# A change to a kernel

A Trainium2 kernel in raw Bass for eight cores. Each change is traced through the code before it is run; then its result is given, and at the end why.

## The inputs

From the reference program:

~~~python
kernel_name = 'mk_conv_preact_d1_conv_nhwc64_936563'
_drawn_inputs = setup_inputs
def setup_inputs(seed: int = 0):
    np.random.seed(seed)
    _w = jnp.asarray
    def _rec_inputs():
        import jax
        import jax.numpy as jnp
        _gk = jax.random.key(seed)
        x = -1.504e-05 + 0.9999 * jax.random.normal(jax.random.fold_in(_gk, 1), (1024, 64, 14, 64), jnp.float32)
        return x
    x = _rec_inputs()
    def _L0_conv_setup():
        import jax, jax.numpy as jnp
        import numpy as np
        EMB = 64
        SEQ = 14
        C = 64
        B = 1024
        LN_EPS = 1e-05
        key = jax.random.key(seed)
        ks = jax.random.split(key, 8)
        s = 1.0 / np.sqrt(EMB)
        return {'x': jax.random.normal(ks[0], (B, C, SEQ, EMB), dtype=jnp.float32), 'w_c': jax.random.normal(ks[1], (SEQ, SEQ), dtype=jnp.float32) * (1.0 / np.sqrt(SEQ)), 'Wq': jax.random.normal(ks[2], (EMB, EMB), dtype=jnp.float32) * s, 'bq': jax.random.normal(ks[3], (EMB,), dtype=jnp.float32) * 0.01, 'Wk': jax.random.normal(ks[4], (EMB, EMB), dtype=jnp.float32) * s, 'bk': jax.random.normal(ks[5], (EMB,), dtype=jnp.float32) * 0.01, 'Wv': jax.random.normal(ks[6], (EMB, EMB), dtype=jnp.float32) * s, 'bv': jax.random.normal(ks[7], (EMB,), dtype=jnp.float32) * 0.01, 'ln_g': jnp.ones((SEQ,), dtype=jnp.float32), 'ln_b': jnp.zeros((SEQ,), dtype=jnp.float32)}
    _L0_conv_all = _L0_conv_setup()
    _L0_conv_in = {k: v for k, v in _L0_conv_all.items() if k in ('w_c', 'Wq', 'bq', 'Wk', 'bk', 'Wv', 'bv', 'ln_g', 'ln_b', )}
    del _L0_conv_all
    return {
        "x": x,
        "L0_conv_w_c": _L0_conv_in["w_c"],
        "L0_conv_Wq": _L0_conv_in["Wq"],
        "L0_conv_bq": _L0_conv_in["bq"],
        "L0_conv_Wk": _L0_conv_in["Wk"],
        "L0_conv_bk": _L0_conv_in["bk"],
        "L0_conv_Wv": _L0_conv_in["Wv"],
        "L0_conv_bv": _L0_conv_in["bv"],
        "L0_conv_ln_g": _L0_conv_in["ln_g"],
        "L0_conv_ln_b": _L0_conv_in["ln_b"],
    }
def setup_inputs(seed=0):
    import zlib
    import numpy as np
    out = dict(_drawn_inputs(seed))
    spreads = {'L0_conv_ln_g': (1.0, 0.6), 'L0_conv_ln_b': (0.0, 2.0)}
    factors = {'L0_conv_bq': 57.636, 'L0_conv_bk': 64.0, 'L0_conv_bv': 5.651}
    for name, (base, spread) in spreads.items():
        noise = np.random.default_rng([zlib.crc32(name.encode()), seed]).standard_normal(out[name].shape)
        drawn = base * np.exp(spread * noise) if base else spread * noise
        out[name] = jnp.asarray(drawn.astype(out[name].dtype))
    for name, factor in factors.items():
        out[name] = (out[name] * factor).astype(out[name].dtype)
    return out
~~~

## The kernel

This version passes the check below. Lines that stand in the diff are not repeated here, as marked.

~~~python
from contextlib import ExitStack
import numpy as np
import concourse.bass as bass
from concourse import mybir
F32 = mybir.dt.float32
ALU = mybir.AluOpType
ACT = mybir.ActivationFunctionType
AX_X = mybir.AxisListType.X
CORES = 8
P = 128
QUAD = 32
PAIR = 2
# ... lines 13 to 39 stand in the diff
        def psum(name, shape):
            return ctx.enter_context(nc.psum_tensor(name, shape, F32))
        def sem(name):
            return ctx.enter_context(nc.semaphore(name))
# ... lines 44 to 50 stand in the diff
        half_all = part["half"].rearrange("p (n s) -> p n s", s=PAIR)
        minus_half = sb("minus_half", [P, GN_PAIRS])
# ... lines 53 to 62 stand in the diff
        gnsq = sb("gnsq", [P, GN_PAIRS])
        gvar = sb("gvar", [P, GN_PAIRS])
# ... lines 65 to 70 stand in the diff
        esum = sb("esum", [P, NB])
        cent = sb("cent", [P, NB, SEQ])
        cg = sb("cg", [P, NB, SEQ])
        sq = sb("sq", [P, NB, SEQ])
        ssum = sb("ssum", [P, NB])
        lve = sb("lve", [P, NB])
        lln = sb("lln", [P, NB])
        lrs0 = sb("lrs0", [P, NB])
        nw = [sb(f"nw{n}", [P, NB]) for n in range(3)]
        lrs = sb("lrs", [P, NB])
        t1 = sb("t1", [P, NB, SEQ])
        t2 = sb("t2", [P, NB, SEQ])
        tmax = sb("tmax", [P, NB])
        t3 = sb("t3", [P, NB, SEQ])
        ex = sb("ex", [P, NB, SEQ])
        den = sb("den", [P, NB])
        rden = sb("rden", [P, NB])
# ... lines 88 to 102 stand in the diff
        weights_mm = sem("weights_mm")
# ... lines 104 to 109 stand in the diff
        gm_mm = sem("gm_mm")
        gneg_ready = sem("gneg_ready")
        gnsq_ready = sem("gnsq_ready")
# ... lines 113 to 125 stand in the diff
        mix_mm = sem("mix_mm")
        esum_ready = sem("esum_ready")
        cent_ready = sem("cent_ready")
        cg_ready = sem("cg_ready")
        sq_ready = sem("sq_ready")
        ssum_ready = sem("ssum_ready")
        lve_ready = sem("lve_ready")
        lln_ready = sem("lln_ready")
        lrs0_ready = sem("lrs0_ready")
        nw_ready = sem("nw_ready")
        lrs_ready = sem("lrs_ready")
        t1_ready = sem("t1_ready")
        t2_ready = sem("t2_ready")
        tmax_ready = sem("tmax_ready")
        t3_ready = sem("t3_ready")
        ex_ready = sem("ex_ready")
        den_ready = sem("den_ready")
        rden_ready = sem("rden_ready")
        rdens_ready = sem("rdens_ready")
        att_ready = sem("att_ready")
        att_t_ready = sem("att_t_ready")
# ... lines 147 to 155 stand in the diff
                eng.wait_ge(semaphore, value)
        def has(q):
            return 0 <= q < NP
        def unit(u):
# ... lines 160 to 186 stand in the diff
        def _(pool):
            nc.gpsimd.memset(minus_half[:], -0.5).then_inc(cleared, 1)
# ... lines 189 to 199 stand in the diff
                k = q % B_SLOTS
                pool.wait_ge(gvar_ready, groups(q))
# ... lines 202 to 209 stand in the diff
                nc.gpsimd.tensor_tensor(t3[:], t2[:], tmax[:].unsqueeze(2).to_broadcast([P, NB, SEQ]),
                                        ALU.subtract).then_inc(t3_ready, 1)
            def centred_times_weight(u):
                pool.wait_ge(cent_ready, u + 1)
                after(pool, t1_ready, u)
                nc.gpsimd.tensor_tensor(cg[:], cent[:], g_all[:], ALU.mult).then_inc(cg_ready, 1)
            def normalise_attention(u):
                pool.wait_ge(rden_ready, u + 1)
                nc.gpsimd.tensor_tensor(rden_s[:], rden[:].unsqueeze(2).to_broadcast([P, NB, PAIR]), half_all,
                                        ALU.mult).then_inc(rdens_ready, 1)
                pool.wait_ge(rdens_ready, u + 1)
                after(pool, att_t_ready, u)
                nc.gpsimd.tensor_tensor(
                    att[:, :, 0:ROWS].rearrange("p n (s k) -> p n s k", s=PAIR),
                    ex[:].unsqueeze(2).to_broadcast([P, NB, PAIR, SEQ]),
                    rden_s[:].unsqueeze(3).to_broadcast([P, NB, PAIR, SEQ]),
                    ALU.mult).then_inc(att_ready, 1)
            def layer_norm(u):
                pool.wait_ge(lrs0_ready, u + 1)
                pool.wait_ge(lve_ready, u + 1)
                nc.gpsimd.tensor_tensor(nw[0][:], lrs0[:], lrs0[:], ALU.mult).then_inc(nw_ready, 1)
                pool.wait_ge(nw_ready, 3 * u + 1)
                nc.gpsimd.tensor_tensor(nw[1][:], nw[0][:], lve[:], ALU.mult).then_inc(nw_ready, 1)
                pool.wait_ge(nw_ready, 3 * u + 2)
                nc.gpsimd.tensor_tensor(nw[2][:], three[:], nw[1][:], ALU.subtract).then_inc(nw_ready, 1)
                pool.wait_ge(nw_ready, 3 * u + 3)
                nc.gpsimd.tensor_tensor(lrs[:], nw[2][:], lrs0[:], ALU.mult).then_inc(lrs_ready, 1)
                pool.wait_ge(cg_ready, u + 1)
                pool.wait_ge(lrs_ready, u + 1)
                nc.gpsimd.tensor_tensor(t1[:], cg[:], lrs[:].unsqueeze(2).to_broadcast([P, NB, SEQ]),
                                        ALU.mult).then_inc(t1_ready, 1)
                pool.wait_ge(t1_ready, u + 1)
                after(pool, t3_ready, u)
                nc.gpsimd.tensor_tensor(t2[:], t1[:], b_all[:], ALU.add).then_inc(t2_ready, 1)
# ... lines 244 to 255 stand in the diff
                    if unit(u):
                        layer_norm(u)
        @block.scalar
        def _(act):
            act.dma_start(const[:], consts).then_inc(const_loaded, DMA)
            nc.scalar.preload_act_table_set("natural_log_exp_and_others")
            act.wait_ge(cleared, CLEARED)
            def energies_out(q):
                act.wait_ge(e_mm, q + 1)
                after(act, mix_mm, (q // UNIT - 2) + 1)
                nc.scalar.activation(en[:, q // UNIT % 2, q % UNIT].rearrange("p n s k -> p (n s k)"),
# ... lines 267 to 288 stand in the diff
                act.wait_ge(aggr_ready, q + 1)
                after(act, gm_mm, groups(q - 2 * GN_PAIRS))
                m, n = q // GN_PAIRS % 2, q % GN_PAIRS
                nc.scalar.activation(mean_sq[:, m, n:n + 1], moments[:, m, n, 0:1],
                                     ACT.Square).then_inc(mean_sq_ready, 1)
            def squares(u):
                act.wait_ge(cent_ready, u + 1)
                after(act, ssum_ready, u)
                nc.scalar.activation(sq[:], cent[:], ACT.Square).then_inc(sq_ready, 1)
            def exponential(u):
                act.wait_ge(t3_ready, u + 1)
                after(act, att_ready, u)
                nc.scalar.activation(ex[:], t3[:], ACT.Exp).then_inc(ex_ready, 1)
            def first_rsqrt(u):
                act.wait_ge(ssum_ready, u + 1)
                nc.scalar.activation(lln[:], ssum[:], ACT.Ln, bias=ln_eps[:, 0:1],
                                     scale=1.0 / SEQ).then_inc(lln_ready, 1)
                after(act, nw_ready, 3 * u)
                nc.scalar.activation(lve[:], ssum[:], ACT.Identity, bias=ln_eps[:, 0:1],
                                     scale=1.0 / SEQ).then_inc(lve_ready, 1)
                act.wait_ge(lln_ready, u + 1)
                after(act, lrs_ready, u)
                nc.scalar.activation(lrs0[:], lln[:], ACT.Exp, scale=-0.5).then_inc(lrs0_ready, 1)
            for q in STEPS:
                u = q // UNIT - 1
                if has(q - 1):
                    energies_out(q - 1)
# ... lines 316 to 343 stand in the diff
                after(dve, mean_sq_ready, q - 2 * GN_PAIRS + 1)
                nc.vector.bn_aggr(moments[:, q // GN_PAIRS % 2, q % GN_PAIRS],
                                  stats[:, q % 2].rearrange("p j t -> p (j t)")).then_inc(aggr_ready, 1)
# ... lines 347 to 353 stand in the diff
                k = q % B_SLOTS
                dve.wait_ge(gneg_ready, groups(q))
                nc.vector.tensor_tensor(gnsq[:], group_moments[:, :, 0], gneg[:, k:k + GN_PAIRS],
                                        ALU.mult).then_inc(gnsq_ready, 1)
            def group_variance(q):
                dve.wait_ge(gnsq_ready, groups(q))
                after(dve, gve_ready, groups(q - GN_PAIRS))
# ... lines 361 to 377 stand in the diff
                nc.vector.reduce_sum(esum[:], mixed, AX_X).then_inc(esum_ready, 1)
            def centre(u):
                dve.wait_ge(esum_ready, u + 1)
                after(dve, cg_ready, u)
                after(dve, sq_ready, u)
                nc.vector.scalar_tensor_tensor(
                    out=cent[:], in0=esum[:].unsqueeze(2).to_broadcast([P, NB, SEQ]), scalar=-1.0 / SEQ,
                    in1=mixed, op0=ALU.mult, op1=ALU.add).then_inc(cent_ready, 1)
            def square_sums(u):
                dve.wait_ge(sq_ready, u + 1)
                after(dve, lrs0_ready, u)
                nc.vector.reduce_sum(ssum[:], sq[:], AX_X).then_inc(ssum_ready, 1)
            def maxima(u):
                dve.wait_ge(t2_ready, u + 1)
                nc.vector.reduce_max(tmax[:], t2[:], AX_X).then_inc(tmax_ready, 1)
            def denominators(u):
                dve.wait_ge(ex_ready, u + 1)
                nc.vector.reduce_sum(den[:], ex[:], AX_X).then_inc(den_ready, 1)
            def reciprocals(u):
                dve.wait_ge(den_ready, u + 1)
                after(dve, rdens_ready, u)
# ... lines 399 to 458 stand in the diff
            for b in range(SETS):
                nc.tensor.matmul(ps_h[batch(b), 0, 0:EMB], part["wq"], part["wk"],
                                 start=True, stop=True).then_inc(weights_mm, 1)
                nc.tensor.matmul(ps_h[batch(b), 0, EMB:EMB + 1], part["wk"], part["bq"],
# ... lines 463 to 511 stand in the diff
                for s in range(PAIR):
                    m = nc.tensor.matmul(mixed, part[f"mix{s}"],
# ... lines 514 to 561 stand in the diff
        layout[name] = (at, rows, n)
        at += n
    return layout, at
def packed(w_c, Wq, bq, Wk, bk, Wv, bv, ln_g, ln_b, nb):
    seq, emb = w_c.shape[0], Wq.shape[0]
    layout, width = const_layout(seq, emb, nb)
    const = np.zeros((P, width), np.float32)
    def put(name, a):
        at, rows, n = layout[name]
        const[0:rows, at:at + n] = a
    row = np.arange(P)
    put("group", np.where(row[:, None] // GN_GROUP == row[None, :] // GN_GROUP, np.float32(1 / GN_GROUP), 0))
    for s in range(PAIR):
        mix = np.zeros((P, P), np.float32)
        for r in range(P // QUAD):
            at = slice(QUAD * r + seq * s, QUAD * r + seq * (s + 1))
# ... lines 578 to 583 stand in the diff
    put("bv", np.tile(bv, SETS)[:, None])
    put("ln_g", np.tile(ln_g, nb)[None, :])
    put("ln_b", np.tile(ln_b, nb)[None, :])
    half = np.stack([(row % QUAD) // seq == s for s in range(PAIR)], 1).astype(np.float32)
    put("half", np.tile(half, nb))
    return const
def kernel(x, L0_conv_w_c, L0_conv_Wq, L0_conv_bq, L0_conv_Wk, L0_conv_bk, L0_conv_Wv, L0_conv_bv,
           L0_conv_ln_g, L0_conv_ln_b):
    import concourse.bacc as bacc
    from concourse.bass_utils import run_bass_kernel_spmd
# ... lines 594 to 607 stand in the diff
    args.append(nc.dram_tensor("out_t", (pairs, P, C * SEQ), F32, kind="ExternalOutput").ap())
    conv_preact_kernel(nc, *args, SEQ, EMB)
    r = run_bass_kernel_spmd(nc, cores, core_ids=list(range(CORES)))
    out = np.stack([r.results[c]["out_t"] for c in range(CORES)])
    return np.ascontiguousarray(
        out.reshape(CORES, pairs, SETS, EMB, C, SEQ).transpose(0, 1, 2, 4, 5, 3)).reshape(B, C, SEQ, EMB)
~~~

## The check

Each version is built for the chip and then run in the instruction-level simulator with its race detector on. The run must end, and the outputs must be finite and agree with the reference within bounds. A version can fail by a data race, a semaphore race, a deadlock, NaN or inf, wrong values, a read of memory that it has not written, or a refusal by the build. The simulator fills memory that was never written with NaN and refuses most reads of bytes that still belong to an earlier tile. The race detector takes semaphore waits and drains, with what follows from them, as order. Queue order serves between TensorE's matmuls and transposes, except in the row-tile case below; on another engine it does not order a compute instruction's write after an earlier compute instruction's read, whatever the distance. It also counts as data races, when nothing orders them, two engines on one PSUM bank and 32-partition quadrant, reads included; two matmuls from different row tiles of one tiling mode into one bank and quadrant; and two Pool instructions in which different Q7 cores both read or both write the same 16 partitions, the cores being counted from each operand's start partition. A wait on an engine's compute instruction covers its earlier compute instructions. Most reads of SBUF or PSUM bytes last written under another tensor's name are refused, padding included.

## Change 1, to the kernel above

~~~diff
--- before.py
+++ after.py
@@ -13,27 +13,33 @@
 SETS = 2
 SIDES = 2
 UNIT = 2
-X_SLOTS = 14
+SIDE_BLOCKS = 8
+FOUR = 64
+X_SLOTS = 16
 V_SLOTS = 8
 W_SLOTS = 4
 RES_SLOTS = 4
 B_SLOTS = 16
-O_LAG = 3 * UNIT
-STATS_LEAD = 4
+BD_SLOTS = 2
+O_LAG = 7
+STATS_LEAD = 5
 GN_PAIRS = 2
 GN_GROUP = 2
 GN_EPS = 1e-5
 LN_EPS = 1e-5
 def conv_preact_kernel(nc, x_t, consts, out_t, SEQ, EMB):
     NP, _, COLS = x_t.shape
-    HALF = COLS // SIDES
+    GROUPS = COLS // FOUR
     ROWS = PAIR * SEQ
-    N = HALF // ROWS
+    DATA = 2 * ROWS
+    HALF = GROUPS // 2 * DATA
+    N = GROUPS
+    BLOCKS = SIDE_BLOCKS
     NB = UNIT * N
     NU = NP // UNIT
     SCALE = float(EMB) ** -0.5
-    assert NP % UNIT == 0 and NP % GN_PAIRS == 0 and X_SLOTS % GN_PAIRS == 0
-    assert SETS * EMB == P and ROWS <= QUAD and HALF <= 512 and N * EMB == 1024 and UNIT * N * SEQ <= 448
+    assert NP % UNIT == 0 and NP % GN_PAIRS == 0 and UNIT == GN_PAIRS and GROUPS == 2 * BLOCKS
+    assert SETS * EMB == P and ROWS <= QUAD and DATA <= FOUR and HALF <= 448 and UNIT * N * SEQ <= 448
     with ExitStack() as ctx:
         def sb(name, shape, dt=F32):
             return ctx.enter_context(nc.sbuf_tensor(name, shape, dt))
@@ -44,7 +50,7 @@
         layout, width = const_layout(SEQ, EMB, NB)
         const = sb("const", [P, width])
         part = {name: const[0:rows, at:at + n] for name, (at, rows, n) in layout.items()}
-        aw = sb("aw", [P, 2 * EMB])
+        aw = sb("aw", [P, P + EMB])
         w_col = sb("w_col", [P, 1])
         g_all = sb("g_all", [P, NB, SEQ])
         b_all = sb("b_all", [P, NB, SEQ])
@@ -53,10 +59,10 @@
         three = sb("three", [P, NB])
         ln_eps = sb("ln_eps", [P, 1])
         xt = sb("xt", [P, X_SLOTS, COLS])
-        res = sb("res", [P, RES_SLOTS, SIDES, HALF])
-        wts = sb("wts", [P, W_SLOTS, 2 * EMB])
-        ht = sb("ht", [P, SIDES, HALF])
-        vs = sb("vs", [P, V_SLOTS, N, EMB])
+        res = sb("res", [P, RES_SLOTS, 2 * HALF])
+        wts = sb("wts", [P, W_SLOTS, P + EMB])
+        hbd = sb("hbd", [P, 2, 2 * GROUPS, SETS, QUAD])
+        vs = sb("vs", [P, V_SLOTS, SETS, BLOCKS, EMB])
         stats = sb("stats", [P, 2, SIDES, 6])
         moments = sb("moments", [P, 2, GN_PAIRS, 2])
         mean_sq = sb("mean_sq", [P, 2, GN_PAIRS])
@@ -65,6 +71,7 @@
         gve = sb("gve", [P, GN_PAIRS])
         gneg = sb("gneg", [P, B_SLOTS])
         gscale = sb("gscale", [P, B_SLOTS])
+        gshift = sb("gshift", [P, B_SLOTS])
         h_bias = sb("h_bias", [P, B_SLOTS])
         o_bias = sb("o_bias", [P, B_SLOTS])
         en = sb("en", [P, 2, UNIT, N, PAIR, SEQ])
@@ -88,15 +95,18 @@
         rden_s = sb("rden_s", [P, NB, PAIR])
         att = sb("att", [P, NB, QUAD])
         att_t = sb("att_t", [P, 2, UNIT, N, QUAD])
+        att_bd = sb("att_bd", [P, BD_SLOTS, UNIT, SETS, 2, BLOCKS, QUAD])
         ps_h = psum("ps_h", [P, SIDES, 512])
-        ps_v = psum("ps_v", [P, N, EMB])
+        ps_v = psum("ps_v", [P, SETS, BLOCKS * EMB])
         ps_e = psum("ps_e", [P, 512])
         ps_m = psum("ps_m", [P, 512])
-        ps_o = psum("ps_o", [P, SIDES, 512])
+        ps_o = psum("ps_o", [P, 2, 512])
         mixed = ps_m[:, 0:NB * SEQ].rearrange("p (n k) -> p n k", k=SEQ)
         at_small = NB * SEQ
         group_moments = ps_m[:, at_small:at_small + 2 * GN_PAIRS].rearrange("p (n t) -> p n t", t=2)
-        bias_sums = ps_m[:, at_small + 2 * GN_PAIRS:at_small + 2 * GN_PAIRS + 2]
+        at_bias = at_small + 2 * GN_PAIRS
+        h_sums = ps_m[:, at_bias:at_bias + GN_PAIRS]
+        o_sums = ps_m[:, at_bias + GN_PAIRS:at_bias + 2 * GN_PAIRS]
         const_loaded = sem("const_loaded")
         cleared = sem("cleared")
         scaled = sem("scaled")
@@ -104,6 +114,7 @@
         weights_done = sem("weights_done")
         xt_loaded = [sem(f"xt_loaded{k}") for k in range(X_SLOTS)]
         stored = [sem(f"stored{k}") for k in range(RES_SLOTS)]
+        att_moved = [sem(f"att_moved{k}") for k in range(BD_SLOTS)]
         bn_ready = sem("bn_ready")
         aggr_ready = sem("aggr_ready")
         mean_sq_ready = sem("mean_sq_ready")
@@ -113,13 +124,14 @@
         gvar_ready = sem("gvar_ready")
         gve_ready = sem("gve_ready")
         gscale_ready = sem("gscale_ready")
+        gshift_ready = sem("gshift_ready")
         wts_ready = sem("wts_ready")
         bias_mm = sem("bias_mm")
         h_bias_ready = sem("h_bias_ready")
         o_bias_ready = sem("o_bias_ready")
         h_mm = sem("h_mm")
         v_mm = sem("v_mm")
-        ht_ready = sem("ht_ready")
+        hbd_ready = sem("hbd_ready")
         vs_ready = sem("vs_ready")
         e_mm = sem("e_mm")
         en_ready = sem("en_ready")
@@ -147,9 +159,9 @@
         o_mm = sem("o_mm")
         res_ready = sem("res_ready")
         DMA = 16
-        CLEARED = 7
-        WEIGHTS = 3
-        TILES = SETS * SIDES
+        CLEARED = 9
+        WEIGHTS = 2 + SETS
+        MOVES = 2 * SETS * 2
         block = ctx.enter_context(nc.Block())
         def after(eng, semaphore, value):
             if value > 0:
@@ -160,27 +172,46 @@
             return 0 <= u < NU
         def fills(q, slots=X_SLOTS):
             return (q // slots + 1) * DMA
+        def moves(u):
+            return (u // BD_SLOTS + 1) * MOVES * DMA
         def groups(q):
             return q // GN_PAIRS + 1
         def columns(q, at=0, n=COLS):
             return xt[:, q % X_SLOTS, at:at + n]
+        def data_columns(q, j):
+            return columns(q, j * COLS // 2, COLS // 2).rearrange("p (g w) -> p g w", w=FOUR)[:, :, 0:DATA]
         def batch(b):
             return slice(EMB * b, EMB * b + EMB)
-        def side(b):
-            return EMB * (SETS - 1 - b)
-        STEPS = range(-STATS_LEAD, NP + O_LAG + 1)
+        STEPS = range(-STATS_LEAD, NP + O_LAG)
         @block.sync
         def _(sp):
             def load(q):
                 sp.dma_start(columns(q), x_t[q]).then_inc(xt_loaded[q % X_SLOTS], DMA)
+            def store(q):
+                k = q % RES_SLOTS
+                sp.wait_ge(res_ready, 2 * (q + 1))
+                sp.dma_start(out_t[q], res[:, k]).then_inc(stored[k], DMA)
+            def move_attention(u):
+                k = u % BD_SLOTS
+                sp.wait_ge(att_t_ready, u + 1)
+                after(sp, o_mm, UNIT * (u - BD_SLOTS + 1))
+                for c in range(2):
+                    for b in range(SETS):
+                        for j in range(2):
+                            rows, to = FOUR * c + QUAD * b, FOUR * c + ROWS * j
+                            sp.dma_start(att_bd[to:to + ROWS, k, :, b, j],
+                                         att_t[rows:rows + ROWS, u % 2, :, BLOCKS * j:BLOCKS * (j + 1)]
+                                         ).then_inc(att_moved[k], DMA)
             for q in range(X_SLOTS):
                 load(q)
-            for o in range(NP):
-                sp.wait_ge(res_ready, o + 1)
-                k = o % RES_SLOTS
-                sp.dma_start(out_t[o], res[:, k].rearrange("p j c -> p (j c)")).then_inc(stored[k], DMA)
-                if has(o + X_SLOTS):
-                    load(o + X_SLOTS)
+            for q in STEPS:
+                o, u = q - O_LAG, (q - STATS_LEAD) // UNIT
+                if has(o):
+                    store(o)
+                    if has(o + X_SLOTS):
+                        load(o + X_SLOTS)
+                if q % UNIT == 1 and unit(u):
+                    move_attention(u)
             for k in range(RES_SLOTS):
                 sp.wait_ge(stored[k], len(range(k, NP, RES_SLOTS)) * DMA)
         @block.gpsimd
@@ -189,11 +220,14 @@
             nc.gpsimd.memset(three[:], 3.0).then_inc(cleared, 1)
             nc.gpsimd.memset(ln_eps[:], LN_EPS).then_inc(cleared, 1)
             nc.gpsimd.memset(att[:], 0.0).then_inc(cleared, 1)
+            nc.gpsimd.memset(aw[:], 0.0).then_inc(cleared, 1)
             pool.wait_ge(const_loaded, DMA)
             nc.gpsimd.tensor_scalar(g_all[:].rearrange("p n k -> p (n k)"), part["ln_g"], SCALE / 2, None,
                                     ALU.mult).then_inc(scaled, 1)
             nc.gpsimd.tensor_scalar(b_all[:].rearrange("p n k -> p (n k)"), part["ln_b"], SCALE, None,
                                     ALU.mult).then_inc(scaled, 1)
+            nc.gpsimd.memset(hbd[:], 0.0).then_inc(cleared, 1)
+            nc.gpsimd.memset(att_bd[:], 0.0).then_inc(cleared, 1)
             pool.wait_ge(scaled, 2)
             pool.wait_ge(cleared, CLEARED)
             def group_scale(q):
@@ -202,8 +236,12 @@
                 after(pool, gscale_ready, groups(q - GN_PAIRS))
                 nc.gpsimd.tensor_scalar(gve[:], gvar[:], 0.0, GN_EPS, ALU.max, ALU.add).then_inc(gve_ready, 1)
                 pool.wait_ge(gve_ready, groups(q))
+                after(pool, o_bias_ready, groups(q - B_SLOTS))
                 nc.gpsimd.tensor_tensor(gscale[:, k:k + GN_PAIRS], gve[:], minus_half[:],
                                         ALU.pow).then_inc(gscale_ready, 1)
+                pool.wait_ge(gscale_ready, groups(q))
+                nc.gpsimd.tensor_tensor(gshift[:, k:k + GN_PAIRS], gneg[:, k:k + GN_PAIRS], gscale[:, k:k + GN_PAIRS],
+                                        ALU.mult).then_inc(gshift_ready, 1)
             def softmax_shift(u):
                 pool.wait_ge(tmax_ready, u + 1)
                 after(pool, ex_ready, u)
@@ -244,12 +282,12 @@
             for q in STEPS:
                 u = q // UNIT - 1
                 if q % UNIT == 0:
+                    if has(q + 2):
+                        group_scale(q + 2)
                     if unit(u - 1):
                         softmax_shift(u - 1)
                     if unit(u):
                         centred_times_weight(u)
-                    if has(q + 2):
-                        group_scale(q + 2)
                 else:
                     if unit(u - 1):
                         normalise_attention(u - 1)
@@ -267,22 +305,27 @@
                                      ps_e[:, 0:HALF], ACT.Copy).then_inc(en_ready, 1)
             def h_out(q):
                 k = q % B_SLOTS
-                act.wait_ge(h_mm, TILES * (q + 1))
-                act.wait_ge(h_bias_ready, q + 1)
-                after(act, e_mm, q)
-                nc.scalar.activation(ht[:], ps_h[:, :, 0:HALF], ACT.Identity, bias=h_bias[:, k:k + 1],
-                                     scale=gscale[:, k:k + 1]).then_inc(ht_ready, 1)
+                act.wait_ge(h_mm, q + 1)
+                act.wait_ge(h_bias_ready, groups(q))
+                after(act, e_mm, q - 1)
+                for b in range(SETS):
+                    nc.scalar.activation(
+                        hbd[batch(b), q % 2, :, b, 0:ROWS].rearrange("p (y h) w -> p y h w", y=SIDES),
+                        ps_h[batch(b), :, 0:HALF].rearrange("p y (h w) -> p y h w", w=ROWS),
+                        ACT.Identity, bias=h_bias[batch(b), k:k + 1],
+                        scale=gscale[batch(b), k:k + 1]).then_inc(hbd_ready, 1)
             def v_out(q):
-                act.wait_ge(v_mm, TILES * (q + 1))
+                act.wait_ge(v_mm, SETS * (q + 1))
                 after(act, o_mm, q - V_SLOTS + 1)
-                nc.scalar.activation(vs[:, q % V_SLOTS], ps_v[:], ACT.Copy).then_inc(vs_ready, 1)
+                nc.scalar.activation(vs[:, q % V_SLOTS].rearrange("p b i e -> p b (i e)"), ps_v[:],
+                                     ACT.Copy).then_inc(vs_ready, 1)
             def scaled_weights(q):
                 k = q % B_SLOTS
                 act.wait_ge(gscale_ready, groups(q))
                 if q == 0:
                     act.wait_ge(weights_done, WEIGHTS)
-                after(act, v_mm, TILES * (q - W_SLOTS + 1))
-                after(act, h_mm, TILES * (q - W_SLOTS + 1))
+                after(act, v_mm, SETS * (q - W_SLOTS + 1))
+                after(act, h_mm, q - W_SLOTS + 1)
                 nc.scalar.activation(wts[:, q % W_SLOTS], aw[:], ACT.Copy,
                                      scale=gscale[:, k:k + 1]).then_inc(wts_ready, 1)
             def squared_mean(q):
@@ -316,28 +359,27 @@
                 if q % UNIT == 1 and unit(u):
                     first_rsqrt(u)
                 if has(q):
-                    h_out(q)
                     v_out(q)
-                if q % UNIT == 0:
-                    if unit(u):
-                        squares(u)
-                    if unit(u - 1):
-                        exponential(u - 1)
+                if q % UNIT == 0 and unit(u - 1):
+                    exponential(u - 1)
                 if has(q + 2):
                     scaled_weights(q + 2)
+                if q % UNIT == 0 and unit(u):
+                    squares(u)
+                if has(q + 1):
+                    h_out(q + 1)
                 if has(q + STATS_LEAD):
                     squared_mean(q + STATS_LEAD)
         @block.vector
         def _(dve):
-            nc.vector.memset(ps_e[:], 0.0).then_inc(cleared, 1)
             nc.vector.memset(ps_m[:], 0.0).then_inc(cleared, 1)
-            nc.vector.memset(ps_v[:], 0.0).then_inc(cleared, 1)
+            nc.vector.memset(ps_o[:], 0.0).then_inc(cleared, 1)
             def statistics(q, j):
                 k = q % X_SLOTS
                 if j == 0:
                     dve.wait_ge(xt_loaded[k], fills(q))
                     after(dve, aggr_ready, q - 1)
-                nc.vector.bn_stats(stats[:, q % 2, j], columns(q, HALF * j, HALF)).then_inc(bn_ready, 1)
+                nc.vector.bn_stats(stats[:, q % 2, j], data_columns(q, j)).then_inc(bn_ready, 1)
             def channel_variance(q):
                 dve.wait_ge(bn_ready, SIDES * (q + 1))
                 after(dve, gm_mm, groups(q - 2 * GN_PAIRS))
@@ -347,7 +389,7 @@
             def group_negated(q):
                 k = q % B_SLOTS
                 dve.wait_ge(gm_mm, groups(q))
-                after(dve, bias_mm, 2 * TILES * (q - B_SLOTS + GN_PAIRS))
+                after(dve, gshift_ready, groups(q - B_SLOTS))
                 nc.vector.tensor_scalar(gneg[:, k:k + GN_PAIRS], group_moments[:, :, 0], -1.0, None,
                                         ALU.mult).then_inc(gneg_ready, 1)
             def group_square(q):
@@ -361,17 +403,16 @@
                 nc.vector.tensor_tensor(gvar[:], group_moments[:, :, 1], gnsq[:], ALU.add).then_inc(gvar_ready, 1)
             def biases(q):
                 k = q % B_SLOTS
-                dve.wait_ge(bias_mm, 2 * TILES * (q + 1))
-                if q % UNIT == 1 and unit(q // UNIT - 1):
-                    dve.wait_ge(mix_mm, q // UNIT)
-                if q % GN_PAIRS == 1 and has(q + 1):
-                    dve.wait_ge(gm_mm, groups(q + 1))
+                dve.wait_ge(bias_mm, groups(q))
+                if unit(q // UNIT - 2):
+                    dve.wait_ge(mix_mm, q // UNIT - 1)
                 dve.wait_ge(gscale_ready, groups(q))
-                after(dve, ht_ready, q - B_SLOTS + 1)
-                after(dve, res_ready, q - B_SLOTS + 1)
-                nc.vector.tensor_scalar(h_bias[:, k:k + 1], bias_sums[:, 0:1], w_col[:, 0:1],
-                                        gscale[:, k:k + 1], ALU.add, ALU.mult).then_inc(h_bias_ready, 1)
-                nc.vector.tensor_scalar(o_bias[:, k:k + 1], bias_sums[:, 1:2], part["bv"], None,
+                after(dve, hbd_ready, SETS * (q - B_SLOTS + GN_PAIRS))
+                after(dve, res_ready, 2 * (q - B_SLOTS + GN_PAIRS))
+                nc.vector.scalar_tensor_tensor(out=h_bias[:, k:k + GN_PAIRS], in0=h_sums, scalar=w_col[:, 0:1],
+                                               in1=gscale[:, k:k + GN_PAIRS], op0=ALU.add,
+                                               op1=ALU.mult).then_inc(h_bias_ready, 1)
+                nc.vector.tensor_scalar(o_bias[:, k:k + GN_PAIRS], o_sums, part["bv"], None,
                                         ALU.add).then_inc(o_bias_ready, 1)
             def row_sums(u):
                 dve.wait_ge(mix_mm, u + 1)
@@ -399,60 +440,68 @@
                 nc.vector.reciprocal(rden[:], den[:]).then_inc(rden_ready, 1)
             def transpose_attention(u):
                 dve.wait_ge(att_ready, u + 1)
-                after(dve, o_mm, UNIT * (u - 1))
+                if unit(u - 2):
+                    dve.wait_ge(att_moved[u % BD_SLOTS], moves(u - 2))
                 nc.vector.transpose(att_t[:, u % 2].rearrange("p u n c -> p (u n c)"),
                                     att[:].rearrange("p n c -> p (n c)")).then_inc(att_t_ready, 1)
             def result(q):
                 k = q % B_SLOTS
                 dve.wait_ge(o_mm, q + 1)
-                dve.wait_ge(o_bias_ready, q + 1)
                 after(dve, stored[q % RES_SLOTS], fills(q - RES_SLOTS, RES_SLOTS))
-                nc.vector.scalar_tensor_tensor(
-                    out=res[:, q % RES_SLOTS], in0=ps_o[:, :, 0:HALF], scalar=o_bias[:, k:k + 1],
-                    in1=columns(q).rearrange("p (j c) -> p j c", j=SIDES),
-                    op0=ALU.add, op1=ALU.add).then_inc(res_ready, 1)
+                for c in range(2):
+                    nc.vector.scalar_tensor_tensor(
+                        out=res[:, q % RES_SLOTS].rearrange("p (i c w) -> p i c w", c=2, w=DATA)[:, :, c],
+                        in0=ps_o[:, c, 0:HALF].rearrange("p (i w) -> p i w", w=DATA), scalar=o_bias[:, k:k + 1],
+                        in1=columns(q).rearrange("p (i c w) -> p i c w", c=2, w=FOUR)[:, :, c, 0:DATA],
+                        op0=ALU.add, op1=ALU.add).then_inc(res_ready, 1)
             def product_of_weights():
                 dve.wait_ge(const_loaded, DMA)
-                nc.vector.tensor_copy(aw[:, EMB:2 * EMB], part["wv"]).then_inc(weights_done, 1)
+                dve.wait_ge(cleared, CLEARED)
+                nc.vector.tensor_copy(aw[:, P:P + EMB], part["wv"]).then_inc(weights_done, 1)
                 dve.wait_ge(weights_mm, 2 * SETS)
-                nc.vector.tensor_copy(aw[:, 0:EMB], ps_h[:, 0, 0:EMB]).then_inc(weights_done, 1)
+                for b in range(SETS):
+                    nc.vector.tensor_copy(aw[batch(b), batch(b)], ps_h[batch(b), 0, 0:EMB]).then_inc(weights_done, 1)
                 nc.vector.tensor_copy(w_col[:], ps_h[:, 0, EMB:EMB + 1]).then_inc(weights_done, 1)
             for q in STEPS:
                 u = q // UNIT - 1
                 s = q + STATS_LEAD
                 even = q % UNIT == 0
-                if q == -2:
+                if q == -4:
                     product_of_weights()
-                if even and unit(u):
-                    row_sums(u)
-                if even and has(q + 2):
-                    group_negated(q + 2)
                 if even and unit(u - 1):
                     maxima(u - 1)
                 if not even and unit(u - 1):
                     denominators(u - 1)
-                if even and has(q + 2):
-                    group_square(q + 2)
-                if even and unit(u):
-                    centre(u)
-                if even and has(q + 2):
-                    group_variance(q + 2)
                 if has(s):
                     statistics(s, 0)
                 if not even and unit(u - 1):
                     reciprocals(u - 1)
-                if has(q + 1):
-                    biases(q + 1)
-                if has(s):
-                    statistics(s, 1)
-                if even and unit(u):
-                    square_sums(u)
                 if has(q - O_LAG):
                     result(q - O_LAG)
                 if has(s):
-                    channel_variance(s)
-                if not even and unit(u - 1):
-                    transpose_attention(u - 1)
+                    statistics(s, 1)
+                if even:
+                    if unit(u):
+                        row_sums(u)
+                    if has(s):
+                        channel_variance(s)
+                    if unit(u):
+                        centre(u)
+                    if has(q + 2):
+                        biases(q + 2)
+                    if unit(u):
+                        square_sums(u)
+                else:
+                    if has(q + 3):
+                        group_negated(q + 3)
+                    if has(s):
+                        channel_variance(s)
+                    if has(q + 3):
+                        group_square(q + 3)
+                    if unit(u - 1):
+                        transpose_attention(u - 1)
+                    if has(q + 3):
+                        group_variance(q + 3)
         @block.tensor
         def _(pe):
             pe.wait_ge(const_loaded, DMA)
@@ -463,49 +512,46 @@
                                  start=True, stop=True).then_inc(weights_mm, 1)
             pe.wait_ge(weights_done, WEIGHTS)
             pe.wait_ge(cleared, CLEARED)
-            def projections(q):
-                w = q % W_SLOTS
+            def v_rows(q):
                 pe.wait_ge(wts_ready, q + 1)
                 pe.wait_ge(xt_loaded[q % X_SLOTS], fills(q))
-                after(pe, ht_ready, q)
                 after(pe, vs_ready, q)
-                for j in range(SIDES):
-                    for d in range(0, EMB, QUAD):
+                for i in range(BLOCKS):
+                    for b in range(SETS):
+                        v = nc.tensor.matmul(ps_v[:, b, i * EMB:(i + 1) * EMB],
+                                             columns(q, 2 * i * FOUR, 2 * FOUR)[batch(b)],
+                                             wts[batch(b), q % W_SLOTS, P:P + EMB], start=True, stop=True)
+                        if i == BLOCKS - 1:
+                            v.then_inc(v_mm, 1)
+            def outputs(q):
+                u = q // UNIT
+                pe.wait_ge(att_moved[u % BD_SLOTS], moves(u))
+                pe.wait_ge(vs_ready, q + 1)
+                after(pe, res_ready, 2 * q)
+                for i in range(BLOCKS):
+                    for c in range(2):
                         for b in range(SETS):
-                            lo = EMB * b + d
-                            h = nc.tensor.matmul(ps_h[lo:lo + QUAD, j, 0:HALF], wts[batch(b), w, d:d + QUAD],
-                                                 columns(q, j * HALF, HALF)[batch(b)], start=True, stop=True)
-                            if j == SIDES - 1:
-                                h.then_inc(h_mm, 1)
-                for n in range(N):
-                    for r in range(SIDES):
-                        for b in range(SETS):
-                            lo = side(b) + QUAD * r
-                            v = nc.tensor.matmul(ps_v[lo:lo + ROWS, n],
-                                                 columns(q, r * HALF + n * ROWS, ROWS)[batch(b)],
-                                                 wts[batch(b), w, EMB:2 * EMB], start=True, stop=True)
-                            if n == N - 1:
-                                v.then_inc(v_mm, 1)
-            def bias_products(q):
-                w, k = q % W_SLOTS, q % B_SLOTS
-                pe.wait_ge(wts_ready, q + 1)
-                pe.wait_ge(gneg_ready, groups(q))
-                after(pe, o_bias_ready, q)
-                after(pe, cent_ready, (q - 1) // UNIT - (1 if (q - 1) % UNIT == 0 else 0))
-                for t in range(2):
-                    for d in range(0, EMB, QUAD):
-                        for b in range(SETS):
-                            lo, at = EMB * b + d, EMB * t + d
-                            nc.tensor.matmul(bias_sums[lo:lo + QUAD, t:t + 1], wts[batch(b), w, at:at + QUAD],
-                                             gneg[batch(b), k:k + 1], start=True, stop=True).then_inc(bias_mm, 1)
+                            rows = slice(FOUR * c, FOUR * c + DATA)
+                            o = nc.tensor.matmul(ps_o[batch(b), c, i * DATA:(i + 1) * DATA],
+                                                 vs[rows, q % V_SLOTS, b, i],
+                                                 att_bd[rows, u % BD_SLOTS, q % UNIT, b, :, i, 0:ROWS],
+                                                 start=True, stop=True)
+                o.then_inc(o_mm, 1)
             def group_means(q):
                 m = q // GN_PAIRS % 2
                 pe.wait_ge(mean_sq_ready, q + GN_PAIRS)
                 after(pe, gvar_ready, groups(q - GN_PAIRS))
-                after(pe, o_bias_ready, q - 2)
+                after(pe, o_bias_ready, groups(q - GN_PAIRS))
+                after(pe, cent_ready, q // UNIT - 2)
                 nc.tensor.matmul(group_moments, part["group"], moments[:, m], start=True, stop=False)
                 nc.tensor.matmul(group_moments[:, :, 1], part["group"], mean_sq[:, m],
                                  start=False, stop=True).then_inc(gm_mm, 1)
+            def bias_products(q):
+                k = q % B_SLOTS
+                pe.wait_ge(gshift_ready, groups(q))
+                nc.tensor.matmul(h_sums, aw[:, 0:P], gshift[:, k:k + GN_PAIRS], start=True, stop=True)
+                nc.tensor.matmul(o_sums, part["wv_bd"], gshift[:, k:k + GN_PAIRS], start=True,
+                                 stop=True).then_inc(bias_mm, 1)
             def mixing(u):
                 pe.wait_ge(en_ready, UNIT * (u + 1))
                 after(pe, cent_ready, u)
@@ -514,48 +560,44 @@
                                          en[:, u % 2, :, :, s].rearrange("p u n k -> p (u n) k"),
                                          start=s == 0, stop=s == PAIR - 1)
                 m.then_inc(mix_mm, 1)
-            def outputs(q):
-                pe.wait_ge(att_t_ready, q // UNIT + 1)
-                pe.wait_ge(vs_ready, q + 1)
-                after(pe, res_ready, q)
-                for n in range(N):
-                    for r in range(SIDES):
-                        for b in range(SETS):
-                            lo = side(b) + QUAD * r
-                            rows = slice(lo, lo + ROWS)
-                            o = nc.tensor.matmul(ps_o[batch(b), r, n * ROWS:(n + 1) * ROWS],
-                                                 vs[rows, q % V_SLOTS, n],
-                                                 att_t[rows, q // UNIT % 2, q % UNIT, n, 0:ROWS],
-                                                 start=True, stop=True)
-                o.then_inc(o_mm, 1)
+            def h_columns(q):
+                pe.wait_ge(wts_ready, q + 1)
+                pe.wait_ge(xt_loaded[q % X_SLOTS], fills(q))
+                after(pe, hbd_ready, SETS * q)
+                for j in range(SIDES):
+                    h = nc.tensor.matmul(ps_h[:, j, 0:HALF], wts[:, q % W_SLOTS, 0:P], data_columns(q, j),
+                                         start=True, stop=True)
+                h.then_inc(h_mm, 1)
             def energies(q):
-                pe.wait_ge(ht_ready, q + 1)
+                pe.wait_ge(hbd_ready, SETS * (q + 1))
                 after(pe, en_ready, q)
-                for n in range(N):
-                    for r in range(SIDES):
-                        for b in range(SETS):
-                            lo = side(b) + QUAD * r
-                            e = nc.tensor.matmul(ps_e[lo:lo + ROWS, n * ROWS:(n + 1) * ROWS],
-                                                 ht[batch(b), r, n * ROWS:(n + 1) * ROWS],
-                                                 columns(q, r * HALF + n * ROWS, ROWS)[batch(b)],
-                                                 start=True, stop=True)
+                for j in range(2):
+                    for i in range(BLOCKS):
+                        for c in range(2):
+                            g, m = 2 * i + c, BLOCKS * j + i
+                            e = nc.tensor.matmul(ps_e[FOUR * c:FOUR * (c + 1), m * ROWS:(m + 1) * ROWS],
+                                                 hbd[:, q % 2, 2 * g + j].rearrange("p b w -> p (b w)"),
+                                                 columns(q, g * FOUR + j * ROWS, ROWS), start=True, stop=True)
                 e.then_inc(e_mm, 1)
             for q in STEPS:
                 u = q // UNIT - 1
                 if has(q):
-                    projections(q)
-                if has(q + 1):
-                    bias_products(q + 1)
-                if q % GN_PAIRS == 0 and has(q + 2):
-                    group_means(q + 2)
+                    v_rows(q)
+                if has(q - O_LAG):
+                    outputs(q - O_LAG)
+                if q % UNIT == 1 and has(q + 3):
+                    group_means(q + 3)
+                if q % UNIT == 0 and has(q + 2):
+                    bias_products(q + 2)
                 if q % UNIT == 0 and unit(u):
                     mixing(u)
-                if has(q - O_LAG):
-                    outputs(q - O_LAG)
+                if has(q + 1):
+                    h_columns(q + 1)
                 if has(q):
                     energies(q)
 def const_layout(seq, emb, nb):
-    widths = {"group": (P, P), "mix0": (P, P), "mix1": (P, P), "wv": (P, emb), "wq": (emb, emb), "wk": (emb, emb),
+    widths = {"group": (P, P), "mix0": (P, P), "mix1": (P, P), "wv": (P, emb), "wv_bd": (P, P), "wq": (emb, emb),
+              "wk": (emb, emb),
               "bq": (emb, 1), "bv": (P, 1), "ln_g": (P, nb * seq), "ln_b": (P, nb * seq), "half": (P, nb * PAIR)}
     at, layout = 0, {}
     for name, (rows, n) in widths.items():
@@ -578,6 +620,10 @@
             mix[at, at] = w_c.T
         put(f"mix{s}", mix)
     put("wv", np.tile(Wv.T, (SETS, 1)))
+    wv_bd = np.zeros((P, P), np.float32)
+    for b in range(SETS):
+        wv_bd[emb * b:emb * (b + 1), emb * b:emb * (b + 1)] = Wv.T
+    put("wv_bd", wv_bd)
     put("wq", Wq)
     put("wk", Wk)
     put("bq", bq[:, None])
@@ -594,14 +640,16 @@
     B, C, SEQ, EMB = x.shape
     share = B // CORES
     pairs, slots = share // SETS, C // (SIDES * PAIR)
+    data = 2 * PAIR * SEQ
     x = np.asarray(x).reshape(CORES, pairs, SETS, C, SEQ, EMB)
     consts = packed(*(np.asarray(a) for a in (
         L0_conv_w_c, L0_conv_Wq, L0_conv_bq, L0_conv_Wk, L0_conv_bk, L0_conv_Wv, L0_conv_bv,
         L0_conv_ln_g, L0_conv_ln_b)), UNIT * slots)
     cores = []
     for c in range(CORES):
-        turned = x[c].transpose(0, 1, 4, 2, 3).reshape(pairs, SETS * EMB, C * SEQ)
-        cores.append({"in_x_t": np.ascontiguousarray(turned), "in_consts": consts})
+        turned = np.zeros((pairs, SETS * EMB, C * SEQ // data, FOUR), np.float32)
+        turned[..., 0:data] = x[c].transpose(0, 1, 4, 2, 3).reshape(pairs, SETS * EMB, C * SEQ // data, data)
+        cores.append({"in_x_t": turned.reshape(pairs, SETS * EMB, -1), "in_consts": consts})
     nc = bacc.Bacc("TRN2", target_bir_lowering=False, num_devices=CORES)
     args = [nc.dram_tensor(name, a.shape, mybir.dt.from_np(a.dtype), kind="ExternalInput").ap()
             for name, a in cores[0].items()]
~~~

### Trace

1. Hunks in order, contents only.
 - Constants: X_SLOTS 16, BD_SLOTS 2, O_LAG 7, STATS_LEAD 5; COLS is padded, groups of 64 columns holding 56 of data.
 - Buffers: `aw`/`wts` widen to 192; `hbd` replaces `ht`; `vs` is reshaped; `gshift` and `att_bd` are new.
 - PSUM: `ps_v` [P,2,512], `ps_o` [P,2,512]; `h_sums` and `o_sums` lie in `ps_m`.
 - Semaphores: `att_moved`, `gshift_ready`, `hbd_ready`; CLEARED 9, WEIGHTS 4, MOVES 8.
 - SP: steps with store, load and `move_attention`.
 - Pool: three memsets, `gshift`, `group_scale` moved first.
 - ACT: `h_out` in two halves, one step ahead.
 - DVE: strided statistics, biases by group, results in two halves, new order.
 - PE: every projection rewritten.
 - Host: `wv_bd`, padded input.

2. Shapes. 1024/8/2 gives NP=64; C·SEQ/56=16, so COLS=1024, GROUPS=16, ROWS=28, HALF=448, N=16, NB=32, NU=32. The assertions hold. PSUM is 2+2+1+1+2 = 8 banks. In `ps_m`, mixed takes 0:448, moments 448:452, h_sums 452:454, o_sums 454:456. SBUF is near 194 KB against about 213 KB.

3. Start-up counts. Pool clears minus_half, three, ln_eps, att, aw, hbd, att_bd: 7. DVE clears ps_m, ps_o: 2. Total 9. Weights: one wv copy, two diagonal copies, one w_col: 4. Can it cycle? DVE waits for CLEARED only after its own memsets, Pool needs only `const_loaded`, and PE's first matmuls come before `wait_ge(weights_done, WEIGHTS)`. No cycle.

4. Are PSUM reads without the removed memsets safe? `v_rows` writes 128 partitions × 8×64 in both banks; `energies` writes 64 rows at 0 and 64, 16×28 columns. Each is exactly what ACT reads.

5. Row tiles. `v_rows` contracts partitions of `batch(b)`, so b=0 and b=1 are different row tiles; the output is `ps_v[:, b, ...]`, bank b. `outputs` contracts rows 64c..64c+55 into `ps_o[batch(b), c, ...]`, bank c. The Trainium skill's PSUM page forbids different row tiles in one bank at once; here each bank has one row tile on every trip. The remaining products contract 128 rows, apart from the start-up weights.

6. Layout. `data_columns(q,j)` gives 8×56; chunk h of side y is index 16y+h = 2g+half in `hbd`. `energies` reads `2 * g + j` with g=2i+c against columns 64g+28j, and writes block m=8j+i, rows 64c+32b. The block-diagonal zeros of hbd keep sets apart, and its zero columns 28:32 fill the padding rows.

7. Attention. `transpose_attention` keeps quadrant 64c+32b. The DMA takes 28 rows, blocks 8j..8j+7, [28,2,8,32] on both sides, to rows 64c+28j of `att_bd[..., b, j]`. `vs` row 64c+28j+r of block i is the matching value row. Off-diagonal blocks come from Pool's memset, ordered before SP's write through cleared, att_ready and att_t_ready. Output column order (i,c,56) in `res` equals the original 896.

8. Bias algebra: h_sums = aw^T·(gneg·gscale), then (+w_col)·gscale; o_sums = wv_bd^T·gshift + bv. This equals the earlier product of scaled weights with gneg.

9. PE and DVE both use bank ps_m; can they meet? Take even step 2m.
 - `group_means(2m+2)` at step 2m-1 waits for gvar_ready m+1, o_bias_ready m+1, cent_ready m-1. This covers variance(2m), biases(2m) and centre(m-2), the earlier DVE users.
 - `group_negated(2m+2)` waits for gm_mm m+2.
 - `bias_products(2m+2)` waits for gshift_ready m+2, which follows gvar_ready m+2.
 - row_sums(m-1) waits for mix_mm m. biases(2m+2) waits for bias_mm and, through `q // UNIT - 1`, mix_mm m.
 The first two bias groups have no mixing beside them. At the tail, mixing(31) meets only row_sums and centre. The bank is ordered.

10. Other banks. `h_columns(q)` waits for hbd_ready 2q, `h_out(q)` for h_mm q+1. `v_rows` waits for vs_ready q, `energies` for en_ready q, `outputs` for res_ready 2q. The increment on the final matmul is enough: the skill's TensorE page has matmuls complete in program order.

11. Slot reuse.
 - hbd slot q%2: e_mm q-1 covers energies(q-2).
 - wts: v_mm 2(q-3) and h_mm q-3 cover pair q-4.
 - vs: o_mm q-7 covers pair q-8.
 - att_bd: o_mm 2(u-1) covers unit u-2.
 - att_t: att_moved at moves(u-2), a full count of 8×16 per use. The skill's DMA page warns that in-flight DMAs on one semaphore can meet partial waits; every wait is for the full batch, and the next batch on that slot is issued only after outputs has waited.
 - xt: load(o+16) follows store(o) and res_ready, which covers PE and the earlier DVE reads.

12. The wait on o_bias_ready vanished from `result`. Is o_bias stale? The skill's VectorE page says a same-engine read needs a semaphore. For pairs 62 and 63, group_means(62) only waited for 31 groups, so PE's own wait is not enough. Yet outputs(62) waits for att_moved of unit 31, SP waited for att_t_ready 32, and that transpose (step 67) comes after biases(62) (step 60). The chain covers the write.

13. Group buffers on DVE and Pool. gnsq's rewrite follows gm_mm, which required gvar_ready of the previous group. gneg waits for gshift_ready eight groups back. gscale's rewrite waits for o_bias_ready; is ACT's `h_out(q-15)` also past? gvar_ready for q required cent_ready q/2-2, hence en_ready q-4, an ACT instruction issued after that h_out. esum, likewise, is protected by mixing's cent_ready.

14. Deadlock, middle even step 2m. Pool's group_scale(2m+2) needs variance from DVE step 2m-1. PE runs v_rows, outputs(2m-7) (unit m-4, moved at SP step 2m-3), bias products, mixing(m-1), h_columns(2m+1). ACT starts with energies_out(2m-1), runs exponential(m-2) after DVE's maxima, then scaled_weights, squares(m-1) after centre, h_out(2m+1) with h_bias from step 2m-2. DVE's square_sums waits for squares, which ACT reaches without it. No cycle.

15. Odd step 2m+1: group_means(2m+4) needs squared_mean(2m+5), ACT step 2m. SP stores 2m-6 before moving unit m-2; result(2m-6) needs unit m-3, moved at SP step 2m-1. First: unit 0 moves at step 5, output at 7. Last: transpose at 67, outputs 62 and 63 at 69 and 70, inside the range.

16. Operand rules. biases and result take one PSUM tensor each; partition starts are 0 or 64 for engines, and 28 or 92 appears only on DMA. A 3-D moving operand with a 2-D output, and bn_stats over [P,8,56], have equal element counts; the Trainium skill does not say what the builder demands of the dimensions. 448 elements match the former 448.

17. No fault survives. The riskiest new access is `att_bd`, written by eight DMAs and read by outputs; `pe.wait_ge(att_moved[u % BD_SLOTS], moves(u))` closes it. The remaining doubt is the builder's view of the 3-D operands. The forecast is a pass.

Verdict before the run: it passes the check (chance of passing: 84 in 100).

### Result

The version passed the check. It also gave the right result on a Trainium2 chip.

## Why change 1 passed

A near version deadlocked:

~~~text
DeadlockException: Deadlock detected!
simulate(): machine quiescent with 13 timeline(s) still parked — deadlock:
  Core 0: PE waits for DVE, DVE waits for PE.
  Core 0: PE is stuck at I-5028 (EventSemaphore, just before kernel.py:546): weights_done (Sem104) is 0 and must be >= 4. DVE I-3227 (TensorCopy, kernel.py:460) would add 1, but comes 5 instructions after I-3218, where DVE is stuck; 3 more instructions would add to it.
  Core 0: DVE is stuck at I-3218 (TensorScalarPtr, kernel.py:393): gm_mm (Sem130) is 0 and must be >= 1. PE I-5030 (Matmult, kernel.py:547) would add 1, but comes 2 instructions after I-5028, where PE is stuck; 31 more instructions would add to it.
[cut]
~~~

From that version to this one:

~~~diff
--- before.py
+++ after.py
@@ -467,5 +467,5 @@
                 s = q + STATS_LEAD
                 even = q % UNIT == 0
-                if q == -2:
+                if q == -4:
                     product_of_weights()
                 if even and unit(u - 1):
@@ -621,5 +621,8 @@
         put(f"mix{s}", mix)
     put("wv", np.tile(Wv.T, (SETS, 1)))
-    put("wv_bd", np.kron(np.eye(SETS, dtype=np.float32), Wv.T))
+    wv_bd = np.zeros((P, P), np.float32)
+    for b in range(SETS):
+        wv_bd[emb * b:emb * (b + 1), emb * b:emb * (b + 1)] = Wv.T
+    put("wv_bd", wv_bd)
     put("wq", Wq)
     put("wk", Wk)
~~~

The easiest break is DVE start-up order. PE executes `pe.wait_ge(weights_done, WEIGHTS)` (4) before its loop, and all four increments come from `product_of_weights`. In the DVE loop STEPS starts at -5, and the first odd step with `has(q + 3)` is q=-3. There `group_negated(0)` executes `dve.wait_ge(gm_mm, groups(q))`, value 1. That count comes from PE's `group_means(0)`, which lies behind PE's weights wait.

So the product must be issued before `group_negated(0)` in step -3, and `if q == -4:` does that. Before it DVE has only its two memsets and, in the loop, `statistics` and `channel_variance` for pair 0, and these wait on nothing from PE. Inside the product, `weights_mm` comes from PE matmuls issued ahead of the blocked wait.

With `q == -2` the message shows the cycle. DVE is stuck at I-3218 with gm_mm 0 and needing 1; the weights_done copy I-3227 comes later on DVE. PE is stuck at I-5028 with weights_done 0 and needing 4, ahead of matmul I-5030. The `wv_bd` lines that also differ build the same block-diagonal matrix as `np.kron` and touch no wait. The rule comes from the code and the message: an engine executes its waits in program order, so a wait must not stand before the increment that its own satisfier needs.

The trace in hindsight. The forecast was right. 

The deciding point is only partly reached. Step 3 says "No cycle" from CLEARED and the early matmuls, but never sets `if q == -4:` against `group_negated(0)` at q=-3. Steps 14 and 15 test middle steps and the first and last moves and outputs, not steps -5 to -2.

Step 9 leaves mixing(30) against biases(62) untraced. It closes through `act.wait_ge(ssum_ready, u + 1)` in first_rsqrt(29), ahead of energies_out(61).

The counts recheck: 9 clears, 4 weights, 8 moves, transpose at 67, outputs at 69 and 70. The pass settles step 16's doubt about the 3-D moving operand and `bn_stats`.

To carry over. When a software-pipelined loop moves a wait to an earlier step, run the negative start-up steps by hand. Check that one-time work which another engine awaits before its own loop is issued before the first wait on that engine's loop.
